# A change to a kernel

A Trainium2 kernel in raw Bass. Each change is traced through the code before it is run; then its result is given, and at the end why.

## The inputs

From the reference program:

~~~python
kernel_name = 'mk_gnn_preln_d4_gnn_r32_960b0e'
~~~

The reference program's inputs, by name, type and shape:

~~~text
x: float32 [3125, 64]
src: int32 [50000]
dst: int32 [50000]
edge_attr_32: float32 [50000, 32]
edge_type_16: int32 [50000]
edge_type_8: int32 [50000]
L0_gnn_weight: float32 [16, 64, 64]
L1_gnn_W_l: float32 [64, 64]
L1_gnn_b_l: float32 [64]
L1_gnn_W_r: float32 [64, 64]
L2_gnn_w1: float32 [160, 64]
L2_gnn_b1: float32 [64]
L2_gnn_w2: float32 [64, 64]
L2_gnn_b2: float32 [64]
L2_gnn_w3: float32 [128, 64]
L2_gnn_b3: float32 [64]
L2_gnn_w4: float32 [64, 64]
L2_gnn_b4: float32 [64]
L2_gnn_gamma: float32 [64]
L2_gnn_beta: float32 [64]
L3_gnn_rule_ids: int32 [4]
L3_gnn_W_r: float32 [8, 64, 64]
L3_gnn_Wq_w: float32 [64, 64]
L3_gnn_Wq_bias: float32 [64]
L3_gnn_Wk_w: float32 [192, 64]
L3_gnn_Wk_bias: float32 [64]
L3_gnn_rule_emb: float32 [32, 64]
L3_gnn_bias: float32 [64]
L3_gnn_ln_g: float32 [64]
L3_gnn_ln_b: float32 [64]
~~~

## The kernel

This version passes the check below. Parts that the changes do not touch are left out, as marked.

~~~python
import concourse.bass as bass
from concourse import mybir
from contextlib import ExitStack
P = 128
SG = 8
def network(nc, a, out, N, E):
    fp32, i32, bf16 = mybir.dt.float32, mybir.dt.int32, mybir.dt.bfloat16
    ALU, ACT = mybir.AluOpType, mybir.ActivationFunctionType
    AX = mybir.AxisListType.X
    PE_ = mybir.EngineType.PE
    SP_ = mybir.EngineType.SP
    D = a["x"].shape[1]
    ED = a["edge_attr_32"].shape[1]
    R0 = a["L0_gnn_weight"].shape[0]
    R3 = a["L3_gnn_W_r"].shape[0]
    NR = a["L3_gnn_rule_ids"].shape[0]
    TE = -(-E // P)
    TN = -(-N // P)
    SLOTS = -(-(TE + TN - 1) // (2 * SG)) * 2 * SG
    G = SLOTS // SG
    SC = -(-SLOTS // P)
    NT = TN + 1
    assert NT % 2 == 0 and SLOTS - (TE + TN - 1) <= 1 and G % 2 == 0
    M = NT // 2
    C = NT * D
    ELAST = E - (TE - 1) * P
    NLAST = N - (TN - 1) * P
    EPS = 1e-5
    ctx = ExitStack()
    with ctx:
        def sb(name, shape, dt=fp32):
            return ctx.enter_context(nc.sbuf_tensor(name, shape, dt))
# ... lines 33 to 37 left out
        dst_d = dram("dst_shifted", (TE + 1, P), i32)
        ea_d = dram("edge_attr_padded", (TE * P, ED))
# ... lines 40 to 44 left out
        W = D + 1
        PIECES = (16, 16, 12, 8)
        FIRST = [sum(PIECES[:c]) for c in range(len(PIECES))]
        START = [SG * f for f in FIRST]
# ... lines 49 to 65 left out
        ident = sb("ident", [P, P])
        ident_h = sb("ident_h", [P, P], bf16)
        iota_n = sb("iota_n", [P, P])
        iota_slot = sb("iota_slot", [P, SC])
# ... lines 70 to 72 left out
        zeros = sb("zeros", [P, 512])
        ones = sb("ones", [P, 1])
        fill_i = early(1, [2 * P], i32)
        zero_i = early(1, [P], i32)
        w0 = early(P, [R0, D])
# ... lines 78 to 81 left out
        w1c = early(P, [4, D])
        w2 = early(P, [D])
        w3b = early(D, [D])
        w4 = early(P, [D])
# ... lines 86 to 92 stand in the diff
                "L3_gnn_Wq_bias", "L3_gnn_Wk_bias", "L3_gnn_bias", "L3_gnn_ln_g", "L3_gnn_ln_b"]
        rows = sb("rows", [P, len(ROWS), D])
        rule_ids = sb("rule_ids", [NR, 1], i32)
        rule_rows = sb("rule_rows", [NR, D])
# ... lines 97 to 99 left out
        rel_key = sb("rel_key", [P, R3, D])
        def row(name, t0=0, t1=NT):
            return rows[:, ROWS.index(name), :].unsqueeze(1).broadcast_to([P, t1 - t0, D])
        dst_rows = early(P, [SC, P], i32)
        reach_i = sb("reach_i", [P, SC], i32)
        reach = sb("reach", [P, SC])
        slot_t = sb("slot_t", [P, SC])
        slot_n = sb("slot_n", [P, SC])
# ... lines 108 to 121 left out
        xs = sb("xs", [P, NT, D])
# ... lines 123 to 126 left out
        hT = uvT[:, 2 * C:3 * C].rearrange("p (m k) -> p m k", k=P)
        mean = sb("mean", [P, NT])
        var = sb("var", [P, NT])
        std = sb("std", [P, NT])
# ... lines 131 to 134 left out
        RING = 4
# ... lines 136 to 139 left out
        half = SG * P
# ... lines 141 to 145 left out
        stage = early(P, [4, R0 * D])
        base = sb("base", [P, SC * P])
        rule_e = sb("rule_e", [P, P, NR])
        pack = early(P, [SC, 4, P], i32)
        dprev = early(P, [SC, P], i32)
        dnext = early(P, [SC, P], i32)
        work = [early(P, [SC, P]) for _ in range(4)]
        drel_rows = early(P, [SC, P // 2]).bitcast(bf16)
        ps = ctx.enter_context(nc.psum_tensor("ps", [P, 4096], fp32))
        acc = ps[:, 0:2048]
        aux = ps[:, 2048:4096]
# ... lines 157 to 172 left out
        drop_b = sb("drop_b", [P, 1])
        rescale = sb("rescale", [P, NT])
        den = sb("den", [P, NT])
# ... lines 176 to 182 stand in the diff
        b23 = early(P, [D])
        mean_col = early(P, [1])
        pre = early(P, [NT, D + NR])
        pre2 = early(P, [NT, D])
        HALVES = ((0, 16), (16, NT))
        assert 8 < M <= 16 and M * P + 2 * NR * M <= 2048
        def pair(name):
            return paired[:, PAIRS.index(name), :]
        def part(x, t0, t1):
            return x[:, t0:t1, :]
        PITCH, SHIFT = 73, 3
# ... lines 194 to 200 left out
        def s(name):
            if name not in S:
                S[name] = sem(name)
            return S[name]
        for name in ("init", "const", "scratch", "x_in", "weights", "dst_in", "dve"):
            s(name)
        gat = [s(f"gathered{b}") for b in range(RING)]
# ... lines 208 to 214 stand in the diff
            word = nc.values_load(n_row[0:1, bass.ds(g, 1)], engines=[engine], min_val=0, max_val=(1 << (NBITS + SG - 1)) - 1,
                                  skip_runtime_bounds_check_because="counted on the chip from the destinations")
            n = [nc.snap(word & ((1 << NBITS) - 1), min_val=0, max_val=NT - 1)]
# ... lines 218 to 231 stand in the diff
                    step(RING * it + b, b, G)
            for b in range(RING):
                step(RING * (NB - 1) + b, b, RING - b)
        def landed(eng, l, g, b):
            eng.wait_ge(gat[b], (l * NB + 1) * PER + (g - b) * (PER // RING))
        BIG, FAR = 1e38, 2.0 ** 20
        def chunk(eng, c, step):
            n, first = PIECES[c], FIRST[c]
# ... lines 240 to 246 left out
        def summed(c, lg, left):
            if c == 0:
                return []
            if c == 1:
                return [lg]
            if c == 2:
                return [PIECES[0] + lg] if left > RING else [PIECES[0] + 8 + 2 * (lg - 8) + k for k in range(2)]
            return [FIRST[2] + lg]
        LATE = [FIRST[2] + PIECES[3] + k for k in range(PIECES[2] - PIECES[3])]
        assert PIECES == (16, 16, 12, 8) and sum(PIECES) == G and SC == 4 and RING == 4 and len(LATE) == 4
        NW = 0
        block = ctx.enter_context(nc.Block())
        PER = SG * 16
        WEIGHTS = []
        def weight(dst, src):
# ... lines 262 to 268 stand in the diff
            weight(pair("w1b")[hf, hf], a["L2_gnn_w1"][D:2 * D, :])
            weight(pair("w3a")[hf, hf], a["L2_gnn_w3"][0:D, :])
            weight(pair("wq")[hf, hf], a["L3_gnn_Wq_w"])
# ... lines 272 to 278 stand in the diff
        weight(b2_col, a["L2_gnn_b2"].unsqueeze(1))
        weight(bq_col, a["L3_gnn_Wq_bias"].unsqueeze(1))
        for j in range(4):
            weight(w1c[j * ED:(j + 1) * ED, j, :], a["L2_gnn_w1"][2 * D:2 * D + ED, :])
        for j, name in enumerate(ROWS):
            weight(rows[:, j, :], a[name].unsqueeze(0).broadcast_to([P, D]))
        weight(rule_ids[:], a["L3_gnn_rule_ids"].unsqueeze(1))
        NW = 16 * len(WEIGHTS)
        SCR = 16 * 13
# ... lines 288 to 311 stand in the diff
                sp.dma_start(table[bass.ds(n * P, P), :], stage[:, b, :]).then_inc(tab[b], 16)
            def tables_out(l, table):
                with sp.Fori(0, NT // 4) as it:
                    for b in range(4):
                        table_out(l, 4 * it + b, b, table)
# ... lines 317 to 322 stand in the diff
            sp.wait_ge(s("drel_out"), 16 * SC)
            for src_, table, signal, count in ((h[:], table1_d, "h", 3), (u, table2_d, "plain_table", 1)):
                for k, (t0, t1) in enumerate(HALVES):
                    sp.wait_ge(s(signal), count + k)
                    sp.dma_start(table[t0 * P:t1 * P, :].rearrange("(t p) d -> p t d", p=P), part(src_, t0, t1)).then_inc(s("plain_table_out"), 16)
            def ea_in(g, b):
                n = slot_tiles(SP_, g)
                t = [nc.snap(g * SG + j - n[j], min_val=0, max_val=TE - 1) for j in range(SG)]
                sp.wait_ge(s("eaT_ps"), g + 1)
                for j in range(SG):
                    sp.dma_start(ea[:, b, j * ED:(j + 1) * ED], ea_d[bass.ds(t[j] * P, P), :]).then_inc(eas[b], 16)
# ... lines 334 to 354 left out
        def _(pool):
            nc.gpsimd.iota(iota_n[:], pattern=[[1, P]], base=0, channel_multiplier=0, allow_small_or_imprecise_dtypes=True).then_inc(s("const"), 1)
            nc.gpsimd.iota(iota_tile[:], pattern=[[P, SC]], base=0, channel_multiplier=1, allow_small_or_imprecise_dtypes=True).then_inc(s("const"), 1)
            for c in range(SC):
                nc.gpsimd.iota(iota_slot[:, c:c + 1], pattern=[[1, 1]], base=START[c], channel_multiplier=1, allow_small_or_imprecise_dtypes=True).then_inc(s("const"), 1)
            nc.gpsimd.iota(iota_p[:], pattern=[[1, 1]], base=0, channel_multiplier=1, allow_small_or_imprecise_dtypes=True).then_inc(s("const"), 1)
            nc.gpsimd.iota(iota_node[:], pattern=[[P, NT]], base=0, channel_multiplier=1, allow_small_or_imprecise_dtypes=True).then_inc(s("const"), 1)
            nc.gpsimd.memset(ident[:], 0.0).then_inc(s("ident0"), 1)
# ... lines 363 to 365 left out
            pool.wait_ge(s("init"), INIT)
            dflat = dst_d.rearrange("t k -> (t k)")
            pool.dma_start(dflat[0:1].unsqueeze(0), fill_i[0:1, 0:1]).then_inc(s("scratch_fill"), 16)
            pool.dma_start(dflat[E + 1:(TE + 1) * P].unsqueeze(0), fill_i[0:1, 0:(TE + 1) * P - E - 1]).then_inc(s("scratch_fill"), 16)
# ... lines 370 to 384 stand in the diff
                    at_ = bass.IndirectOffsetOnAxis(ap=idx[:, g * SG + j:g * SG + j + 1], axis=0)
                    nc.gpsimd.indirect_dma_start(dest[:, b, j, :], None, table, at_).then_inc(gat[b], 16)
            pool.wait_ge(s("tables_made"), 1)
            for b in range(4):
                pool.wait_ge(tab[b], 16 * len(range(b, NT, 4)))
            for g in range(G):
# ... lines 391 to 396 stand in the diff
                    if g >= RING:
                        pool.wait_ge(s("used"), l * G + g - RING + 3)
                    gather(l, g, table[:, :], got1, idx1)
            for b in range(4):
# ... lines 401 to 407 stand in the diff
                gather(3, g, table3_d.rearrange("n (r d) -> (n r) d", d=2 * D), got3, idx3)
        @block.vector
        def _(dve):
            V = nc.vector
            chain = [0]
            def link(ins):
# ... lines 414 to 445 stand in the diff
            link(V.tensor_copy(n_words, n_slots[:, :, 0]))
            link(V.tensor_tensor(n_steps, n_slots[:, :, 1:SG], n_slots[:, :, 0:SG - 1], ALU.subtract))
# ... lines 448 to 453 stand in the diff
            link(V.scalar_tensor_tensor(work[0], src_, float(R0), t16, ALU.mult, ALU.add))
            link(V.tensor_copy(work[1], src_))
            link(V.scalar_tensor_tensor(work[2], src_, float(R3), t8, ALU.mult, ALU.add))
            for c in range(SC):
                link(V.tensor_scalar(work[3][:, c, :], dst_[:, c, :], slot_n128[:, c:c + 1], None, ALU.subtract))
            V.tensor_copy(drel_rows, work[3]).then_inc(s("work"), 1)
# ... lines 460 to 471 left out
            dve.sem_inc(s("tables_made"), 1)
            def segment_bounds():
# ... lines 474 to 479 left out
                dve.sem_inc(s("bounds"), 1)
                dve.wait_ge(s("bounds_ps"), 1)
                V.tensor_reduce(low_T[:], aux[0:2 * SC, 1024:1024 + P], AX, ALU.min).then_inc(s("bounds"), 1)
# ... lines 483 to 485 left out
                link(V.tensor_tensor(carried[:], low_b[:, 0], low_b[:, 1], ALU.is_lt))
                link(V.tensor_scalar(low_b[:, 0], low_b[:, 0], FAR, None, ALU.add))
                for c in range(1, SC):
                    link(V.tensor_scalar(held[:, 0, c - 1, :], iota_node[:], low_b[:, 0, c:c + 1], carried[:, c:c + 1], ALU.is_equal, ALU.mult))
# ... lines 490 to 517 stand in the diff
                last.then_inc(s("oh"), 1)
            def onehots_T(k, g, b):
                dve.wait_ge(drows[b], (k * G // 2 + 1) * 16 + (g - b) * 8)
                V.tensor_scalar(ohT[:, b], drow[:, b], iota_p[:, 0:1], None, ALU.is_equal).then_inc(s("ohT"), 1)
            def three_parts(x, rest, cols, signal):
                link(V.tensor_copy(qn[:, 0, :, cols], x))
# ... lines 524 to 546 stand in the diff
                        g = 2 * it + b
                        dve.wait_ge(s("used"), l * G + g + 1)
                        onehots(g, b)
            segment_bounds()
            dve.sem_inc(s("ohT"), 2)
# ... lines 552 to 558 left out
            def blocks(name, ps_):
                for q in range(2):
                    hf = slice(q * D, (q + 1) * D)
# ... lines 562 to 584 left out
            for q in range(2):
                hf = slice(q * D, (q + 1) * D)
# ... lines 587 to 594 left out
            for q in range(2):
                hf = slice(q * D, (q + 1) * D)
                link(V.memset(pair("centre")[hf, hf], -1.0 / D))
            link(V.tensor_tensor(pair("centre"), pair("centre"), ident[:], ALU.add))
# ... lines 599 to 651 left out
            V.tensor_copy(part(u, t0, t1), part(tiles(acc), t0, t1)).then_inc(s("u"), 1)
            for k, (t0, t1) in enumerate(HALVES):
                dve.wait_ge(s("node_mm"), 13 + k)
                V.tensor_tensor(part(v, t0, t1), part(tiles(acc), t0, t1), part(pre2, t0, t1), ALU.add).then_inc(s("silu_in"), 1)
            for k, (t0, t1) in enumerate(HALVES):
                dve.wait_ge(s("node_mm"), 15 + k)
                V.tensor_tensor(part(v, t0, t1), part(tiles(acc), t0, t1), part(h, t0, t1), ALU.add).then_inc(s("centred"), 1)
            deviation(lambda: link(V.tensor_tensor(v, v, row("L2_gnn_gamma"), ALU.mult)))
            for t0, t1 in HALVES:
                link(V.tensor_tensor(part(v, t0, t1), part(v, t0, t1), each(std, t0, t1), ALU.mult))
# ... lines 662 to 670 stand in the diff
            three_parts(pre, pre, slice(0, D + NR), "qn")
            def before3(g, b):
                dve.wait_ge(s("qr_ps"), g + 1)
                onehots_T(1, g, b)
            def score(g, lg, b):
# ... lines 676 to 683 left out
            def weights_of(w, b):
                dve.wait_ge(s("used"), 3 * G + w + 1)
                for j in range(SG):
                    last = V.tensor_scalar(oh[:, b % 2, j, :], iota_n[:], drel[:, bass.ds(w * SG + j, 1)], base[:, bass.ds(w * SG + j, 1)], ALU.is_equal, ALU.mult)
# ... lines 688 to 762 left out
        def _(act):
            A = nc.scalar
            roots, moved, squares = [0], [0], [0]
            def root():
                for t0, t1 in HALVES:
                    squares[0] += 1
                    act.wait_ge(s("centred"), squares[0])
                    A.activation(part(u, t0, t1), part(v, t0, t1), ACT.Square).then_inc(s("squared"), 1)
                roots[0] += 1
                act.wait_ge(s("var"), roots[0])
                A.activation(std[:], var[:], ACT.Sqrt).then_inc(s("std"), 1)
            def take_transposed(dest):
                for m in range(0, M, 4):
                    n = min(4, M - m)
# ... lines 777 to 795 stand in the diff
            for k, (t0, t1) in enumerate(HALVES):
                act.wait_ge(s("elu_in"), 1 + k)
                A.activation(part(v, t0, t1), part(v, t0, t1), ACT.Exp).then_inc(s("elu_exp"), 1)
            root()
            take_transposed(hT)
            def take_ea(g, b):
                act.wait_ge(s("eaT_ps"), g + 3)
                act.wait_ge(s("eb_ps"), g + 1)
                A.copy(eaT[:, b % 2], tp[b % 2][:, 0:2 * P].rearrange("p (q k) -> p q k", q=2)).then_inc(s("eaT_sb"), 1)
# ... lines 805 to 815 left out
            A.copy(part(u, t0, t1), part(tiles(acc), t0, t1)).then_inc(s("u_second"), 1)
            take_transposed(uT)
            for k, (t0, t1) in enumerate(HALVES):
                act.wait_ge(s("silu_in"), 1 + k)
                A.activation(part(u, t0, t1), part(v, t0, t1), ACT.Silu).then_inc(s("silu_out"), 1)
            take_transposed(uT)
# ... lines 822 to 828 stand in the diff
                    if c >= 2:
                        act.wait_ge(s("used"), 3 * G + g - 2 * PIECES[0] + 3)
                    A.copy(values[:, bass.ds(START[c] % (2 * P) + lg * SG, SG), 0:D], got3[:, b, :, 0:D]).then_inc(s("values"), 1)
                return step
            for c in range(SC):
# ... lines 834 to 836 left out
                if c:
                    A.activation(drop[:], drop[:], ACT.Exp, scale=float(D) ** -0.5).then_inc(s("drop"), 1)
                A.activation(prob[:, 0:n, :], prob[:, 0:n, :], ACT.Exp, scale=float(D) ** -0.5).then_inc(s("exp_out"), 1)
            root()
        @block.tensor
        def _(pe):
            T = nc.tensor
            moved, mms = [0], [0]
            pe.sem_inc(s("used"), 2)
            pe.sem_inc(s("eaT_ps"), 2)
            pe.sem_inc(s("eb_ps"), 2)
            pe.sem_inc(s("qr_ps"), 2)
# ... lines 849 to 865 stand in the diff
                        pe.wait_ge(*ready[m > 0])
                    if moved[0] >= 2:
                        pe.wait_ge(s("T_sb"), moved[0] - 1)
                    for j in range(m, min(M, m + 4)):
                        last = T.transpose(tp[moved[0] % 2][:, (j - m) * P:(j - m + 1) * P], part(src, 2 * j, 2 * j + 2).rearrange("p t d -> p (t d)"), ident[:])
                    last.then_inc(s("T_ps"), 1)
                    moved[0] += 1
            def node_products(dest, lhs, w, more=None):
                for k, (t0, t1) in enumerate(HALVES):
                    pe.wait_ge(s("T_sb"), moved[0] - (2, 0)[k])
                    for m in range(t0 // 2, t1 // 2):
                        last = T.matmul(dest[:, m * P:(m + 1) * P], lhs[:, m, :], w, start=True, stop=True)
                        if more is not None:
                            last = T.matmul(dest[:, M * P + 2 * NR * m:M * P + 2 * NR * (m + 1)], lhs[:, m, :], more, start=True, stop=True)
                    last.then_inc(s("node_mm"), 1)
            def both(name, count):
                return (s(name), count), (s(name), count + 1)
# ... lines 883 to 898 stand in the diff
                    T.matmul(acc[:, 512 * c:512 * c + 512], zeros[:, 0:P], zeros[:], start=True, stop=True, skip_group_check=True)
            def sum_into_nodes(b, n, rows_, counts=False):
                for j in range(SG):
                    last = T.matmul(acc[:, bass.ds(n[j] * D, D)], oh[:, b, j, :], rows_[:, j, :], start=False, stop=True, skip_group_check=True)
                    if counts:
                        last = T.matmul(acc[:, bass.ds(n[j] + C, 1)], oh[:, b, j, :], ones[:], start=False, stop=True, skip_group_check=True)
                last.then_inc(s("used"), 1)
            def gathered_sums(l):
                def step(g, b, left):
                    n = slot_tiles(PE_, g)
                    pe.wait_ge(s("oh"), l * G + g + 1)
# ... lines 910 to 920 stand in the diff
            pe.wait_ge(s("n_row"), 1)
            clear_sums()
            pe.wait_ge(s("bounds"), 1)
            for e, (t, k) in enumerate(((open_s, P - 1), (open_e, 0))):
                for c in range(SC):
                    T.transpose(aux[0:1, (e * SC + c) * P:(e * SC + c + 1) * P], t[:, c, k:k + 1], ident[:])
            T.transpose(aux[0:2 * SC, 1024:1024 + P], lows[:], ident[:]).then_inc(s("bounds_ps"), 1)
            pe.wait_ge(s("bounds"), 2)
            T.matmul(aux[:, 1536:1536 + 2 * SC], low_T[:].broadcast_to([2 * SC, P]), ident[0:2 * SC, 0:2 * SC], start=True, stop=True).then_inc(s("bounds_ps"), 1)
            gathered_sums(0)
# ... lines 931 to 936 stand in the diff
            T.transpose(aux[:, 256:256 + P], pair("wq"), ident[:])
            pe.wait_ge(s("rule_rows"), 16)
            T.matmul(aux[0:D, 1024:1024 + NR], rule_rows[:], ident[0:NR, 0:NR], start=True, stop=True)
            pe.wait_ge(s("rel_sum"), 1)
            for r in range(R3):
                last = T.matmul(aux[:, 512 + r * D:512 + (r + 1) * D], rel_sum[0:D, r:r + 1].broadcast_to([D, P]), wk2[:], start=True, stop=True)
            last.then_inc(s("prep_ps"), 1)
# ... lines 944 to 966 left out
            def ea_T(g, b):
                pe.wait_ge(eas[b % 2], PER + (g - b % 2) * (PER // 2))
# ... lines 969 to 976 stand in the diff
                    T.matmul(eb[b % 2][:, 256 * q:256 * q + 256], eaT[:, b % 2, q, :], w1c.rearrange("p s d -> p (s d)"), start=True, stop=False, skip_group_check=True)
                    for j in range(4 * q, 4 * q + 4):
                        for part in range(3):
# ... lines 980 to 998 stand in the diff
            node_transposes(u, *both("silu_out", 1))
# ... lines 1000 to 1013 stand in the diff
                    for j in range(4):
                        dest = qr_ps[2 * (b % 2) + q][:, j * (D + NR):(j + 1) * (D + NR)]
                        for part in range(3):
# ... lines 1017 to 1024 stand in the diff
                    last = T.matmul(acc[:, bass.ds(n[j] * PITCH + SHIFT, W)], oh[:, b % 2, j, :], values[:, bass.ds(lw * SG + j, 1), :].rearrange("p s d -> p (s d)"),
                                    start=False, stop=True, skip_group_check=True)
# ... lines 1027 to 1035 stand in the diff
                late = LATE if c == 3 else []
                pe.wait_ge(s("scored"), 2 + FIRST[c] + PIECES[c])
                T.transpose(room[0][0:n, 0:P], base[:, START[c]:START[c] + n], ident[:]).then_inc(s("sm_ps"), 1)
# ... lines 1039 to 1042 left out
                T.transpose(room[2][0:1, 0:n], back[0:n, 0:1], ident[0:n, 0:n]).then_inc(s("sm_ps"), 1)
# ... lines 1044 to 1068 left out
def kernel(**inputs):
# ... lines 1070 to 1075 left out
    N, E = arrays["x"].shape[0], arrays["src"].shape[0]
# ... lines 1077 to 1079 left out
~~~

## The check

Each version is built for the chip and then run in the instruction-level simulator with its race detector on. The run must end, and the outputs must be finite and agree with the reference within bounds. A version can fail by a data race, a semaphore race, a deadlock, NaN or inf, wrong values, a read of memory that it has not written, or a refusal by the build. The simulator fills memory that was never written with NaN and refuses most reads of bytes that still belong to an earlier tile.

## Change 1, to the kernel above

~~~diff
--- before.py
+++ after.py
@@ -86,7 +86,6 @@
         b2_col = early(D, [1])
         bq_col = early(D, [1])
         wr3 = sb("wr3", [P, R3, D])
-        wk1 = sb("wk1", [P, D])
         wk2 = sb("wk2", [D, D])
         wk3 = sb("wk3", [D, 2, D])
         ROWS = ["L1_gnn_b_l", "L2_gnn_b1", "L2_gnn_b3", "L2_gnn_b4", "L2_gnn_gamma", "L2_gnn_beta",
@@ -176,7 +175,7 @@
         prob = flat[:, 2 * P * W:2 * P * W + P * NR].rearrange("p (s r) -> p s r", r=NR)
         prob_m = flat[:, 2 * P * W + P * NR:2 * P * W + 2 * P * NR].rearrange("p (s r) -> p s r", r=NR)
         assert 2 * P * W + 2 * P * NR <= SLOTS * D
-        PAIRS = ("w1a", "w1b", "w3a", "wq", "wl", "wr", "w23", "w4", "centre")
+        PAIRS = ("wk1", "w1a", "w1b", "w3a", "wq", "wl", "wr", "w23", "w4", "centre")
         paired = early(P, [len(PAIRS), P])
         wqk = early(P, [2 * NR])
         bqk = early(P, [NR])
@@ -208,7 +207,7 @@
         drows = [s("drow_in0"), s("drow_in1")]
         eas = [s("ea_in0"), s("ea_in1")]
         tab = [s(f"table_out{b}") for b in range(4)]
-        INIT = 12
+        INIT, INIT_W = 5, 4
         NB = G // RING
         assert G % RING == 0
         def slot_tiles(engine, g):
@@ -218,14 +217,7 @@
             for j in range(SG - 1):
                 n.append(nc.snap(n[-1] + ((word >> (NBITS + j)) & 1), min_val=0, max_val=NT - 1))
             return n
-        def tables(eng, l, half):
-            for b in range(4):
-                half(l, 0, b, l == 0)
-            with eng.Fori(1, NT // 4) as it:
-                for b in range(4):
-                    half(l, it, b)
-            for n in range(NT // 4 * 4, NT):
-                half(l, n // 4, n % 4)
+        EARLY, AHEAD = 6, 18
         def groups(eng, step):
             with eng.Fori(0, NB - 1) as it:
                 for b in range(RING):
@@ -262,7 +254,6 @@
             WEIGHTS.append((dst, src))
         for q in range(2):
             hf = slice(q * D, (q + 1) * D)
-            weight(w0[hf], a["L0_gnn_weight"].rearrange("r i o -> i r o"))
             weight(wl_rows[:, q, :], a["L1_gnn_W_l"])
             weight(wr_rows[:, q, :], a["L1_gnn_W_r"])
             weight(pair("w1a")[hf, hf], a["L2_gnn_w1"][0:D, :])
@@ -272,7 +263,7 @@
             weight(w2[hf], a["L2_gnn_w2"])
             weight(w4[hf], a["L2_gnn_w4"])
             weight(wr3[hf], a["L3_gnn_W_r"].rearrange("r i o -> i r o"))
-            weight(wk1[hf], a["L3_gnn_Wk_w"][0:D, :])
+            weight(pair("wk1")[hf, hf], a["L3_gnn_Wk_w"][0:D, :])
             weight(wk3[:, q, :], a["L3_gnn_Wk_w"][2 * D:3 * D, :])
         weight(wk2[:], a["L3_gnn_Wk_w"][D:2 * D, :])
         weight(w3b, a["L2_gnn_w3"][D:2 * D, :])
@@ -288,24 +279,22 @@
         @block.sync
         def _(sp):
             full = (TE - 1) * P
+            sp.dma_start(xs[:, 0:TN - 1, :], a["x"][0:(TN - 1) * P, :].rearrange("(t p) d -> p t d", p=P)).then_inc(s("x_in"), 16)
+            sp.wait_ge(s("xs_clear"), 1)
+            sp.dma_start(xs[0:NLAST, TN - 1, :], a["x"][(TN - 1) * P:N, :]).then_inc(s("x_in"), 16)
+            sp.dma_start(dst_rows[:, 0:SC - 1, :], a["dst"][0:(SC - 1) * P * P].rearrange("(c p k) -> p c k", p=P, k=P)).then_inc(s("dst_in"), 16)
             sp.wait_ge(s("init"), INIT)
-            sp.dma_start(dst_rows[:, 0:SC - 1, :], a["dst"][0:(SC - 1) * P * P].rearrange("(c p k) -> p c k", p=P, k=P)).then_inc(s("dst_in"), 16)
             sp.dma_start(dst_rows[0:TE - 1 - (SC - 1) * P, SC - 1, :],
                          a["dst"][(SC - 1) * P * P:full].rearrange("(p k) -> p k", k=P)).then_inc(s("dst_in"), 16)
+            dflat = dst_d.rearrange("t k -> (t k)")
+            sp.dma_start(dflat[1:E + 1].rearrange("(p k) -> p k", k=E // 16), a["dst"].rearrange("(p k) -> p k", k=E // 16)).then_inc(s("scratch"), 16)
             for j, name in enumerate(("src", "dst", "edge_type_16", "edge_type_8")):
                 sp.dma_start(pack_d[0:TE - 1, j * P:(j + 1) * P], a[name][0:full].rearrange("(t k) -> t k", k=P)).then_inc(s("scratch"), 16)
                 sp.dma_start(pack_d[TE - 1:TE, j * P:j * P + ELAST], a[name][full:E].unsqueeze(0)).then_inc(s("scratch"), 16)
             for j, f in enumerate((zero_i, fill_i, zero_i, zero_i)):
                 sp.dma_start(pack_d[TE - 1:TE, j * P + ELAST:(j + 1) * P], f[0:1, 0:P - ELAST]).then_inc(s("scratch"), 16)
-            dflat = dst_d.rearrange("t k -> (t k)")
-            sp.dma_start(dflat[1:E + 1].rearrange("(p k) -> p k", k=E // 16), a["dst"].rearrange("(p k) -> p k", k=E // 16)).then_inc(s("scratch"), 16)
-            sp.wait_ge(s("init"), INIT)
-            sp.dma_start(xs[:, 0:TN - 1, :], a["x"][0:(TN - 1) * P, :].rearrange("(t p) d -> p t d", p=P)).then_inc(s("x_in"), 16)
-            sp.dma_start(xs[0:NLAST, TN - 1, :], a["x"][(TN - 1) * P:N, :]).then_inc(s("x_in"), 16)
-            for d, w in WEIGHTS:
-                sp.dma_start(d, w).then_inc(s("weights"), 16)
-            sp.dma_start(ea_d[0:E, :].rearrange("(p k) d -> p (k d)", p=16), a["edge_attr_32"].rearrange("(p k) d -> p (k d)", p=16)).then_inc(s("ea_scratch"), 16)
-            sp.dma_start(ea_d[E:TE * P, :].rearrange("n d -> (n d)").unsqueeze(0), zeros[0:1, :].unsqueeze(1).broadcast_to([1, (TE * P - E) * ED // 512, 512])).then_inc(s("ea_scratch"), 16)
+            for q in range(2):
+                sp.dma_start(w0[q * D:(q + 1) * D], a["L0_gnn_weight"].rearrange("r i o -> i r o")).then_inc(s("w0_in"), 16)
             def table_out(l, n, b, table):
                 sp.wait_ge(s("tabA"), NT * l + n + 1)
                 sp.wait_ge(s("tabB"), NT * l + n + 1)
@@ -317,6 +306,11 @@
                 for n in range(NT // 4 * 4, NT):
                     table_out(l, n, n % 4, table)
             tables_out(0, table0_d)
+            sp.wait_ge(s("init_w"), INIT_W)
+            for d, w in WEIGHTS:
+                sp.dma_start(d, w).then_inc(s("weights"), 16)
+            sp.dma_start(ea_d[0:E, :].rearrange("(p k) d -> p (k d)", p=16), a["edge_attr_32"].rearrange("(p k) d -> p (k d)", p=16)).then_inc(s("ea_scratch"), 16)
+            sp.dma_start(ea_d[E:TE * P, :].rearrange("n d -> (n d)").unsqueeze(0), zeros[0:1, :].unsqueeze(1).broadcast_to([1, (TE * P - E) * ED // 512, 512])).then_inc(s("ea_scratch"), 16)
             sp.wait_ge(s("work"), 1)
             for c in range(SC):
                 sp.dma_start(drel_d[START[c]:START[c] + ROWS_OF[c], :], drel_rows[0:ROWS_OF[c], c, :]).then_inc(s("drel_out"), 16)
@@ -370,15 +364,13 @@
             pool.wait_ge(s("scratch_fill"), 32)
             pool.wait_ge(s("scratch"), SCR)
             pool.wait_ge(s("slot_t"), 1)
+            pool.wait_ge(s("pack_clear"), 1)
             for c in range(SC):
                 n = min(P, SLOTS - START[c])
                 at_ = bass.IndirectOffsetOnAxis(ap=slot_ti[0:n, c:c + 1], axis=0)
                 nc.gpsimd.indirect_dma_start(pack[0:n, c, :, :].rearrange("p a k -> p (a k)"), None, pack_d[:, :], at_).then_inc(s("packed"), 16)
                 nc.gpsimd.indirect_dma_start(dprev[0:n, c, :], None, dst_d[:, :], at_).then_inc(s("packed"), 16)
                 nc.gpsimd.indirect_dma_start(dnext[0:n, c, :], None, dst_d[:, :], at_, element_offset=2).then_inc(s("packed"), 16)
-            pool.wait_ge(s("weights"), NW)
-            nc.gpsimd.indirect_dma_start(rule_rows[:], None, a["L3_gnn_rule_emb"][:, :],
-                                         bass.IndirectOffsetOnAxis(ap=rule_ids[:, 0:1], axis=0)).then_inc(s("rule_rows"), 16)
             def gather(l, g, table, dest, idx):
                 b = g % RING
                 for j in range(SG):
@@ -391,6 +383,9 @@
                 if g >= RING:
                     pool.wait_ge(s("used"), g - RING + 3)
                 gather(0, g, table0_d.rearrange("n (r d) -> (n r) d", d=D), got1, idx0)
+            pool.wait_ge(s("weights"), NW)
+            nc.gpsimd.indirect_dma_start(rule_rows[:], None, a["L3_gnn_rule_emb"][:, :],
+                                         bass.IndirectOffsetOnAxis(ap=rule_ids[:, 0:1], axis=0)).then_inc(s("rule_rows"), 16)
             for l, table in ((1, table1_d), (2, table2_d)):
                 pool.wait_ge(s("plain_table_out"), 32 * l)
                 for g in range(G):
@@ -401,7 +396,7 @@
                 pool.wait_ge(tab[b], 32 * len(range(b, NT, 4)))
             for g in range(G):
                 if g == RING - 1:
-                    pool.wait_ge(s("node_mm"), 18)
+                    pool.wait_ge(s("node_mm"), 20)
                 if g >= RING:
                     pool.wait_ge(s("scored"), g - RING + 3)
                     pool.wait_ge(s("values"), g - RING + 1)
@@ -414,32 +409,62 @@
                 chain[0] += 1
                 ins.then_inc(s("dve"), 1)
                 dve.wait_ge(s("dve"), chain[0])
-            V.memset(zeros[:], 0.0).then_inc(s("init"), 1)
-            V.memset(ones[:], 1.0).then_inc(s("init"), 1)
+            V.memset(xs[:, TN - 1:NT, :], 0.0).then_inc(s("xs_clear"), 1)
             V.memset(fill_i[:], -1).then_inc(s("init"), 1)
             V.memset(zero_i[:], 0).then_inc(s("init"), 1)
-            V.memset(xs[:, TN - 1:NT, :], 0.0).then_inc(s("init"), 1)
-            V.memset(w1c[:], 0.0).then_inc(s("init"), 1)
-            V.memset(paired, 0.0).then_inc(s("init"), 1)
-            V.memset(wqk, 0.0).then_inc(s("init"), 1)
-            V.memset(pack[:, SC - 1, :, :], 0).then_inc(s("init"), 1)
+            V.memset(dst_rows[:, SC - 1, :], 0).then_inc(s("init"), 1)
             V.memset(dprev[:, SC - 1, :], 0).then_inc(s("init"), 1)
             V.memset(dnext[:, SC - 1, :], 0).then_inc(s("init"), 1)
-            V.memset(dst_rows[:, SC - 1, :], 0).then_inc(s("init"), 1)
-            link(V.memset(base[:, SLOTS:], 0.0))
+            def stage_free(eng, l, n):
+                before = l * len(range(n % 4, NT, 4)) + n // 4
+                if before:
+                    eng.wait_ge(tab[n % 4], 16 * before)
+            def table_half(n):
+                dve.wait_ge(s("tab_ps"), n + 1)
+                stage_free(dve, 0, n)
+                V.tensor_copy(stage[:, n % 4, 0:512], acc[:, (n % 2) * 1024:(n % 2) * 1024 + 512]).then_inc(s("tabA"), 1)
+            sums, squares = [0], [0]
+            def centred(x, t0, t1):
+                link(V.tensor_reduce(mean[:, t0:t1], part(x, t0, t1), AX, ALU.add))
+                link(V.tensor_scalar(mean[:, t0:t1], mean[:, t0:t1], 1.0 / D, None, ALU.mult))
+                V.tensor_tensor(part(v, t0, t1), part(x, t0, t1), mean[:, t0:t1].unsqueeze(2).broadcast_to([P, t1 - t0, D]), ALU.subtract).then_inc(s("centred"), 1)
+            def deviation(between=None):
+                for t0, t1 in HALVES:
+                    squares[0] += 1
+                    dve.wait_ge(s("squared"), squares[0])
+                    link(V.tensor_reduce(var[:, t0:t1], part(u, t0, t1), AX, ALU.add))
+                V.tensor_scalar(var[:], var[:], 1.0 / D, EPS, ALU.mult, ALU.add).then_inc(s("var"), 1)
+                sums[0] += 1
+                if between:
+                    between()
+                dve.wait_ge(s("std"), sums[0])
+                link(V.reciprocal(std[:], std[:]))
+            def each(x, t0, t1):
+                return x[:, t0:t1].unsqueeze(2).broadcast_to([P, t1 - t0, D])
+            def rectified():
+                deviation()
+                for t0, t1 in HALVES:
+                    V.scalar_tensor_tensor(part(h, t0, t1), part(v, t0, t1), 0.0, each(std, t0, t1), ALU.max, ALU.mult).then_inc(s("h"), 1)
+            dve.wait_ge(s("x_in"), 32)
+            centred(xs, *HALVES[0])
             dve.wait_ge(s("dst_in"), 32)
             dve.wait_ge(s("const"), 9)
             link(V.tensor_scalar(reach_i[:], dst_rows[:, :, P - 1], 7, None, ALU.arith_shift_right))
             link(V.tensor_tensor(reach[:], reach_i[:], iota_tile[:], ALU.add))
             link(V.tensor_scalar(slot_t[:], iota_tile[:], float(TE - 1), 1e6, ALU.is_ge, ALU.mult))
             V.tensor_tensor(reach[:], reach[:], slot_t[:], ALU.add).then_inc(s("reach"), 1)
+            centred(xs, *HALVES[1])
+            rectified()
+            link(V.memset(pack[:, SC - 1, :, :], 0))
+            dve.sem_inc(s("pack_clear"), 1)
             dve.wait_ge(s("reach_row"), 1)
-            link(V.tensor_copy(ident_h[:], ident[:]))
             for c in range(SC):
-                link(V.tensor_scalar(work[0][:, :, :].rearrange("p c k -> p (c k)"), aux[:, 0:SC * P], iota_slot[:, c:c + 1], None, ALU.is_lt, ALU.add, accum_out=slot_t[:, c:c + 1]))
+                link(V.tensor_scalar(work[0][:, :, :].rearrange("p c k -> p (c k)"), aux[:, 1024:1024 + SC * P], iota_slot[:, c:c + 1], None, ALU.is_lt, ALU.add, accum_out=slot_t[:, c:c + 1]))
             link(V.tensor_copy(slot_ti[:], slot_t[:]))
             link(V.tensor_tensor(slot_n[:], iota_slot[:], slot_t[:], ALU.subtract))
             V.tensor_scalar(slot_n128[:], slot_n[:], float(P), None, ALU.mult).then_inc(s("slot_t"), 1)
+            for n in range(EARLY):
+                table_half(n)
             dve.wait_ge(s("rows_ps"), 1)
             n_ps = aux[0:1, 512:512 + SLOTS].rearrange("o (g j) -> o g j", j=SG)
             link(V.tensor_copy(n_slots, n_ps))
@@ -448,6 +473,13 @@
             for j in range(SG - 1):
                 link(V.scalar_tensor_tensor(n_words, n_steps[:, :, j], float(1 << (NBITS + j)), n_words, ALU.mult, ALU.add))
             V.tensor_copy(n_row[:], n_words).then_inc(s("n_row"), 1)
+            V.memset(zeros[:], 0.0).then_inc(s("init_w"), 1)
+            V.memset(ones[:], 1.0)
+            V.memset(w1c[:], 0.0).then_inc(s("init_w"), 1)
+            V.memset(paired, 0.0).then_inc(s("init_w"), 1)
+            V.memset(wqk, 0.0).then_inc(s("init_w"), 1)
+            V.memset(base[:, SLOTS:], 0.0)
+            link(V.tensor_copy(ident_h[:], ident[:]))
             dve.wait_ge(s("packed"), 16 * 3 * SC)
             dve.wait_ge(s("slot_t"), 1)
             src_, dst_, t16, t8 = (pack[:, :, j, :] for j in range(4))
@@ -490,28 +522,6 @@
                 link(V.tensor_scalar(held[:, 1], held[:, 0], -1.0, 1.0, ALU.mult, ALU.add))
                 link(V.memset(carry_f[:], -BIG))
                 link(V.memset(carry_b[:], -BIG))
-            sums, squares = [0], [0]
-            def centred(x, t0, t1):
-                link(V.tensor_reduce(mean[:, t0:t1], part(x, t0, t1), AX, ALU.add))
-                link(V.tensor_scalar(mean[:, t0:t1], mean[:, t0:t1], 1.0 / D, None, ALU.mult))
-                V.tensor_tensor(part(v, t0, t1), part(x, t0, t1), mean[:, t0:t1].unsqueeze(2).broadcast_to([P, t1 - t0, D]), ALU.subtract).then_inc(s("centred"), 1)
-            def deviation(between=None):
-                for t0, t1 in HALVES:
-                    squares[0] += 1
-                    dve.wait_ge(s("squared"), squares[0])
-                    link(V.tensor_reduce(var[:, t0:t1], part(u, t0, t1), AX, ALU.add))
-                V.tensor_scalar(var[:], var[:], 1.0 / D, EPS, ALU.mult, ALU.add).then_inc(s("var"), 1)
-                sums[0] += 1
-                if between:
-                    between()
-                dve.wait_ge(s("std"), sums[0])
-                link(V.reciprocal(std[:], std[:]))
-            def each(x, t0, t1):
-                return x[:, t0:t1].unsqueeze(2).broadcast_to([P, t1 - t0, D])
-            def rectified():
-                deviation()
-                for t0, t1 in HALVES:
-                    V.scalar_tensor_tensor(part(h, t0, t1), part(v, t0, t1), 0.0, each(std, t0, t1), ALU.max, ALU.mult).then_inc(s("h"), 1)
             def onehots(g, b):
                 for j in range(SG):
                     last = V.tensor_scalar(oh[:, b, j, :], iota_n[:], drel[:, bass.ds(g * SG + j, 1)], None, ALU.is_equal)
@@ -524,23 +534,9 @@
                 link(V.tensor_tensor(rest, x, qn[:, 0, :, cols], ALU.subtract))
                 link(V.tensor_copy(qn[:, 1, :, cols], rest))
                 V.tensor_tensor(qn[:, 2, :, cols], rest, qn[:, 1, :, cols], ALU.subtract).then_inc(s(signal), 1)
-            dve.wait_ge(s("x_in"), 32)
-            for t0, t1 in HALVES:
-                centred(xs, t0, t1)
-            rectified()
-            evens = [0]
-            def table_half(l, q, b, first=False):
-                n = 4 * q + b
-                dve.wait_ge(s("tab_ps"), NT * l + n + 1)
-                if not first:
-                    dve.wait_ge(tab[b], 16 * (l * len(range(b, NT, 4)) + q))
-                if l == 0:
-                    V.tensor_copy(stage[:, b, 0:512], acc[:, (b % 2) * 1024:(b % 2) * 1024 + 512]).then_inc(s("tabA"), 1)
-                else:
-                    V.tensor_tensor(stage[:, b, :].rearrange("p (r q d) -> p r q d", q=2, d=D)[:, :, 1, :],
-                                    acc[:, (b % 2) * 1024 + 512:(b % 2) * 1024 + 512 + D].unsqueeze(1).broadcast_to([P, R3, D]),
-                                    rel_key[:], ALU.add).then_inc(s("tabA"), 1)
-            tables(dve, 0, table_half)
+            dve.wait_ge(s("tabA"), AHEAD)
+            for n in range(AHEAD, NT):
+                table_half(n)
             def simple_loop(l):
                 with dve.Fori(0, G // 2) as it:
                     for b in range(2):
@@ -662,9 +658,13 @@
                 link(V.tensor_tensor(part(xs, t0, t1), part(xs, t0, t1), part(v, t0, t1), ALU.add))
                 centred(xs, t0, t1)
             rectified()
-            tables(dve, 1, table_half)
-            for k, (t0, t1) in enumerate(HALVES):
-                dve.wait_ge(s("node_mm"), 17 + k)
+            for n in range(NT):
+                dve.wait_ge(s("node_mm"), 17 + (n >= HALVES[1][0]))
+                stage_free(dve, 1, n)
+                V.tensor_tensor(stage[:, n % 4, :].rearrange("p (r q d) -> p r q d", q=2, d=D)[:, :, 1, :],
+                                aux[:, n * D:(n + 1) * D].unsqueeze(1).broadcast_to([P, R3, D]), rel_key[:], ALU.add).then_inc(s("tabA"), 1)
+            for k, (t0, t1) in enumerate(HALVES):
+                dve.wait_ge(s("node_mm"), 19 + k)
                 link(V.tensor_tensor(pre[:, t0:t1, 0:D], part(tiles(aux), t0, t1), row("L3_gnn_Wq_bias", t0, t1), ALU.add))
             link(V.tensor_tensor(pre[:, :, D:D + NR], aux[:, M * P:M * P + NT * NR].rearrange("p (t r) -> p t r", r=NR),
                                  bqk.unsqueeze(1).broadcast_to([P, NT, NR]), ALU.add))
@@ -777,19 +777,21 @@
                     act.wait_ge(s("T_ps"), moved[0] + 1)
                     A.copy(dest[:, m:m + n, :], tp[moved[0] % 2][:, 0:n * P].rearrange("p (m k) -> p m k", m=n)).then_inc(s("T_sb"), 1)
                     moved[0] += 1
-            def table_half(l, q, b, first=False):
-                n = 4 * q + b
-                act.wait_ge(s("tab_ps"), NT * l + n + 1)
-                if not first:
-                    act.wait_ge(tab[b], 16 * (l * len(range(b, NT, 4)) + q))
-                if l == 0:
-                    A.copy(stage[:, b, 512:1024], acc[:, (b % 2) * 1024 + 512:(b % 2) * 1024 + 1024]).then_inc(s("tabB"), 1)
-                else:
-                    A.copy(stage[:, b, :].rearrange("p (r q d) -> p r q d", q=2, d=D)[:, :, 0, :],
-                           acc[:, (b % 2) * 1024:(b % 2) * 1024 + 512].rearrange("p (r d) -> p r d", d=D)).then_inc(s("tabB"), 1)
+            def stage_free(l, n):
+                before = l * len(range(n % 4, NT, 4)) + n // 4
+                if before:
+                    act.wait_ge(tab[n % 4], 16 * before)
             root()
             take_transposed(hT)
-            tables(act, 0, table_half)
+            for n in range(NT):
+                act.wait_ge(s("tab_ps"), n + 1)
+                stage_free(0, n)
+                at_ = (n % 2) * 1024
+                if n == EARLY:
+                    act.wait_ge(s("tabA"), EARLY)
+                if EARLY <= n < AHEAD:
+                    A.copy(stage[:, n % 4, 0:512], acc[:, at_:at_ + 512]).then_inc(s("tabA"), 1)
+                A.copy(stage[:, n % 4, 512:1024], acc[:, at_ + 512:at_ + 1024]).then_inc(s("tabB"), 1)
             root()
             take_transposed(hT)
             take_transposed(uT)
@@ -822,7 +824,11 @@
             root()
             root()
             take_transposed(hT)
-            tables(act, 1, table_half)
+            for n in range(NT):
+                act.wait_ge(s("tab_ps"), NT + n + 1)
+                stage_free(1, n)
+                A.copy(stage[:, n % 4, :].rearrange("p (r q d) -> p r q d", q=2, d=D)[:, :, 0, :],
+                       acc[:, (n % 4) * 512:(n % 4) * 512 + 512].rearrange("p (r d) -> p r d", d=D)).then_inc(s("tabB"), 1)
             def step3(c):
                 def step(g, lg, b, left):
                     landed(act, 3, g, b)
@@ -849,17 +855,8 @@
             pe.wait_ge(s("const"), 9)
             pe.wait_ge(s("reach"), 1)
             for c in range(SC):
-                last = T.matmul(aux[:, c * P:(c + 1) * P], reach[:, c:c + 1].broadcast_to([P, P]), ident[:], start=True, stop=True)
+                last = T.matmul(aux[:, 1024 + c * P:1024 + (c + 1) * P], reach[:, c:c + 1].broadcast_to([P, P]), ident[:], start=True, stop=True)
             last.then_inc(s("reach_row"), 1)
-            pe.wait_ge(s("slot_t"), 1)
-            for c in range(SC):
-                last = T.transpose(aux[0:1, 512 + START[c]:512 + START[c] + P], slot_n[:, c:c + 1], ident[:])
-            last.then_inc(s("rows_ps"), 1)
-            pe.wait_ge(s("work"), 1)
-            for j in range(4):
-                for c in range(SC):
-                    last = T.transpose(aux[:, 512 * j + START[c]:512 * j + START[c] + P], work[j][:, c, :], ident[:])
-                last.then_inc(s("work_T"), 1)
             def node_transposes(src, *ready):
                 for m in range(0, M, 4):
                     if m in (0, HALVES[1][0] // 2):
@@ -883,16 +880,17 @@
             def table_ps(l, n):
                 hf = slice((n % 2) * D, (n % 2) * D + D)
                 lhs = hT[hf, n // 2, :]
-                if l or n >= 2:
-                    pe.wait_ge(s("tabA"), NT * l + n - 1)
-                    pe.wait_ge(s("tabB"), NT * l + n - 1)
-                at_ = (n % 2) * 1024
                 if l == 0:
+                    if n >= 2:
+                        pe.wait_ge(s("tabA"), n - 1)
+                        pe.wait_ge(s("tabB"), n - 1)
+                    at_ = (n % 2) * 1024
                     for r in range(2):
                         last = T.matmul(acc[:, at_ + 512 * r:at_ + 512 * r + 512], lhs, w0[hf].rearrange("p r d -> p (r d)")[:, 512 * r:512 * r + 512], start=True, stop=True)
                 else:
-                    T.matmul(acc[:, at_:at_ + 512], lhs, wr3[hf].rearrange("p r d -> p (r d)"), start=True, stop=True)
-                    last = T.matmul(acc[:, at_ + 512:at_ + 512 + D], lhs, wk1[hf], start=True, stop=True)
+                    if n >= 4:
+                        pe.wait_ge(s("tabB"), NT + n - 3)
+                    last = T.matmul(acc[:, (n % 4) * 512:(n % 4) * 512 + 512], lhs, wr3[hf].rearrange("p r d -> p (r d)"), start=True, stop=True)
                 last.then_inc(s("tab_ps"), 1)
             def clear_sums():
                 for c in range(4):
@@ -910,11 +908,23 @@
                     landed(pe, l, g, b)
                     sum_into_nodes(b % 2, n, got1[:, b], counts=(l == 0))
                 groups(pe, step)
-            pe.wait_ge(s("tables_made"), 1)
-            pe.wait_ge(s("weights"), NW)
             node_transposes(h[:], *both("h", 1))
             pe.wait_ge(s("T_sb"), moved[0])
-            for n in range(NT):
+            pe.wait_ge(s("w0_in"), 32)
+            for n in range(EARLY):
+                table_ps(0, n)
+            pe.wait_ge(s("slot_t"), 1)
+            for c in range(SC):
+                last = T.transpose(aux[0:1, 512 + START[c]:512 + START[c] + P], slot_n[:, c:c + 1], ident[:])
+            last.then_inc(s("rows_ps"), 1)
+            for n in range(EARLY, AHEAD - 2):
+                table_ps(0, n)
+            pe.wait_ge(s("work"), 1)
+            for j in range(4):
+                for c in range(SC):
+                    last = T.transpose(aux[:, 512 * j + START[c]:512 * j + START[c] + P], work[j][:, c, :], ident[:])
+                last.then_inc(s("work_T"), 1)
+            for n in range(AHEAD - 2, NT):
                 table_ps(0, n)
             pe.wait_ge(s("tabA"), NT)
             pe.wait_ge(s("tabB"), NT)
@@ -931,6 +941,7 @@
             node_transposes(h[:], *both("h", 3))
             clear_sums()
             pe.wait_ge(s("T_sb"), moved[0])
+            pe.wait_ge(s("weights"), NW)
             for q, rows_ in enumerate((wl_rows, wr_rows)):
                 T.transpose(aux[:, q * D:(q + 1) * D], rows_[:].rearrange("o q i -> o (q i)"), ident[0:D, 0:D])
             T.transpose(aux[0:D, 128:128 + P], w2, ident[:])
@@ -969,8 +980,7 @@
                 for q in range(2):
                     last = T.transpose(tp[b % 2][:, q * P:(q + 1) * P], ea[:, b % 2, q * P:(q + 1) * P], ident[:])
                 last.then_inc(s("eaT_ps"), 1)
-            def edges2(g, b):
-                n = slot_tiles(PE_, g)
+            def edges2(g, b, n):
                 pe.wait_ge(s("ohT"), g + 3)
                 pe.wait_ge(s("eaT_sb"), g + 1)
                 for q in range(2):
@@ -980,19 +990,21 @@
                             last = T.matmul(eb[b % 2][:, j * D:(j + 1) * D], ohT[:, b % 2, j, :], qn[:, part, bass.ds(n[j], 1), 0:D].rearrange("p t d -> p (t d)"), start=False, stop=True, skip_group_check=True)
                 last.then_inc(s("eb_ps"), 1)
             def step2(g, b, left):
+                n = slot_tiles(PE_, g)
+                if left > 1:
+                    n_next = slot_tiles(PE_, g + 1)
                 if left > 2:
                     pe.wait_ge(s("eaT_sb"), g + 1)
                     ea_T(g + 2, b + 2)
                 if left > 1:
                     pe.wait_ge(s("edge_sum"), g + 1)
-                    edges2(g + 1, b + 1)
-                n = slot_tiles(PE_, g)
+                    edges2(g + 1, b + 1, n_next)
                 pe.wait_ge(s("oh"), 2 * G + g + 1)
                 pe.wait_ge(s("silu"), g + 1)
                 sum_into_nodes(b % 2, n, msg[:, b % 2])
             ea_T(0, 0)
             ea_T(1, 1)
-            edges2(0, 0)
+            edges2(0, 0, slot_tiles(PE_, 0))
             groups(pe, step2)
             node_transposes(u, (s("u"), 3), (s("u_second"), 1))
             node_products(acc, uT, pair("w23"))
@@ -1000,14 +1012,14 @@
             node_products(acc, uT, pair("w4"))
             node_transposes(h[:], *both("h", 7))
             pe.wait_ge(s("T_sb"), moved[0])
+            node_products(aux, hT, pair("wk1"))
             for n in range(NT):
                 table_ps(1, n)
+            pe.wait_ge(s("tabA"), 2 * NT)
             node_products(aux, hT, pair("wq"), more=wqk)
-            pe.wait_ge(s("tabA"), 2 * NT)
             pe.wait_ge(s("tabB"), 2 * NT)
             pe.wait_ge(s("qn"), 2)
-            def query(g, b):
-                n = slot_tiles(PE_, g)
+            def query(g, b, n):
                 pe.wait_ge(s("scored"), g + 1)
                 pe.wait_ge(s("ohT"), G + g + 3)
                 for q in range(2):
@@ -1017,8 +1029,8 @@
                             last = T.matmul(dest, ohT[:, b % 2, 4 * q + j, :], qn[:, part, bass.ds(n[4 * q + j], 1), :].rearrange("p t d -> p (t d)"),
                                             start=(part == 0), stop=(part == 2))
                 last.then_inc(s("qr_ps"), 1)
-            def weigh(w, lw, b):
-                n = slot_tiles(PE_, w)
+            def weigh(w, lw, b, n=None):
+                n = n or slot_tiles(PE_, w)
                 pe.wait_ge(s("oh"), 3 * G + w + 1)
                 pe.wait_ge(s("values"), w + 1)
                 for j in range(SG):
@@ -1027,9 +1039,11 @@
                 last.then_inc(s("used"), 1)
             def step3(c):
                 def step(g, lg, b, left):
-                    query(g, b)
-                    for k, w in enumerate(summed(c, lg, left)):
-                        weigh(w, w if c < 3 else w - 2 * PIECES[0], b if c != 2 or left > RING else k)
+                    n = slot_tiles(PE_, g)
+                    earlier = [(w, slot_tiles(PE_, w)) for w in summed(c, lg, left)]
+                    query(g, b, n)
+                    for k, (w, n_w) in enumerate(earlier):
+                        weigh(w, w if c < 3 else w - 2 * PIECES[0], b if c != 2 or left > RING else k, n_w)
                 return step
             def mix(c):
                 n = ROWS_OF[c]
~~~

### Trace

1. The diff in order.
- `wk1` leaves its own tensor and becomes the first of ten `PAIRS`. `INIT` becomes 5 and `INIT_W` 4. `tables` goes; `EARLY, AHEAD = 6, 18`.
- SP: x, dst and w0 load first, on `x_in`, `dst_in` and `w0_in`. WEIGHTS and `ea_d` move behind `tables_out(0)`.
- Pool: new wait on `pack_clear`; the `rule_rows` gather moves behind the layer 0 gathers; `node_mm` 18 becomes 20.
- DVE: memsets are reordered, the layer norm runs early, and the reach row is read at `aux` 1024. Table halves 0..5 and 18.. of layer 0 stay here. Layer 1 reads `aux[:, n * D:...]`.
- ACT: halves 6..17 of `tabA`, and all of `tabB`.
- PE: reach row to bank 6, table matmuls interleaved with `rows_ps` and `work_T`, layer 1 tables on four `acc` banks, and slot registers loaded earlier.

2. Sizes. `PIECES` sums to 52, so SLOTS = 416. The assertions give NT even, with 8 < M <= 16. NT = 26 serves as the worked example, with M = 13.

3. Do the init counts close? `init` is raised by `fill_i`, `zero_i`, `dst_rows`, `dprev` and `dnext`: 5. `init_w` is raised by `zeros`, `w1c`, `paired` and `wqk`: 4. SP takes `dst_rows[:, 0:SC - 1]` with no wait, and the memset touches only column SC-1. The first x DMA covers tiles 0..TN-2, the memset TN-1 onward, and the second DMA waits for `xs_clear`. `x_in` totals 32 and `dst_in` 32. `scratch` gets 1 + 8 + 4 = 13 increments, equal to `SCR`.

4. `ones` and the tail of `base` have no increment now. PE reads `zeros` in `clear_sums` and `ones` later. The printed `n_row` wait comes before those memsets in DVE order, so it does not cover them. PE also waits `tabA >= NT` first, whose last increments are DVE halves 18.., issued after the memsets and after the `link` on `ident_h`. The Trainium skill calls the VectorE queue strict FIFO. SP reads `zeros` behind `init_w`. Covered.

5. `pack`: the memset is linked, then `pack_clear` is raised, and Pool waits for it before the gathers. `dprev` and `dnext` are covered by `init`.

6. Can `tabA`, raised by two engines, be met by the wrong increments? DVE raises 1..6. ACT executes `act.wait_ge(s("tabA"), EARLY)` before its first, so it raises 7..18. DVE executes `dve.wait_ge(s("tabA"), AHEAD)` before n = 18. Each handover is ordered, so every value has one meaning.

7. Layer 0 by hand. n = 0, 1: PE writes banks 0-1 and 2-3 without a wait. n = 2 waits for both at 1. n = 6 waits for 5, given by DVE after `slot_t`. n = 16 waits for 15, given by ACT. n = 18 waits for 17, n = 19 for 18. DVE at 18 waits `tab[2] >= 64`, four writes from n = 2, 6, 10, 14. The last, n = 25, waits `tab[1] >= 96`. A slot's next DMA needs both halves: `tabB` always comes from ACT after `stage_free`, and the writer of `tabA` waits too. Two DMAs never share a `tab` semaphore in flight.

8. Is there a cycle? PE after n = 5 waits for `slot_t`, which needs `reach_row`, given earlier. Before n = 16 PE waits for `work`, which needs `packed`; its SP inputs are issued before `tables_out(0)`. DVE's `rows_ps` follows PE's sixth table, which needs `tabA` up to 4 only, and DVE has given 6. Weights follow `tables_out(0)`; Pool waits for them after its layer 0 gathers, PE after the third `h`, and neither holds SP's tables. The `work_T` readers are left out (460 to 471), so a weights wait there cannot be seen.

9. Does early use of `aux` collide? The reach row is in bank 6 (`aux` 1024:1536), read by DVE after `rectified` while PE may already transpose h into `tp`. The `tp` definition is among the left-out lines; the Trainium skill says a shared bank and quadrant raises `PSUM_COLLISION`. Moving the row off 0:512 is consistent with `tp` in the lower banks, but the bank of `tp` is not printed. `rows_ps` in bank 5 follows `pe.wait_ge(s("T_sb"), moved[0])`, so ACT has left `tp`. `work_T` covers all banks only after `work`, which follows DVE's read of `n_ps`.

10. PE lost `tables_made`. Its next writes to `aux` after `work_T` are in the bounds part, behind `bounds`, which DVE raises after `tables_made`. Also `tabA >= NT` needs DVE halves issued after it. Closed.

11. Layer 1. `node_products(aux, hT, pair("wk1"))` raises `node_mm` to 17 and 18. With a block-diagonal weight the columns of product m are tiles 2m and 2m+1, so tile n sits at n*D. DVE waits 17 for n < 16 (banks 4-5) and 18 beyond, while PE writes banks 6-7 for the second half. Table n goes to `acc` bank n % 4; n = 4 waits `tabB >= NT + 1`, which is entry 0 copied; n = 25 waits NT + 22, entries through 21. `wq` overwrites `aux` only after `tabA >= 2 * NT`. Its counts are 19 and 20, matching DVE and Pool. `stage_free(1, 0)` asks 16 * 7, all of layer 0.

12. `pair("wk1")` is cleared, then loaded on both diagonal blocks behind `init_w`, and PE waited for `NW`. Pool's first three `got3` gathers may overlay early buffers; they wait for all of `tab`, which follows the `wk1` products. `paired` grows by 512 bytes per partition while 256 leave; the early region's limit is not printed.

13. `rule_rows` is gathered after `NW`, and PE waits for 16 before use. The three-layer ordering on Pool has no return path to PE's wait, since the gathers of layer 0 need only `used`.

14. Registers: step 2 holds 16 slot values, and step 3 in its tail up to 24 on PE. The Trainium skill does not say the register limit. The values come from `n_row`, which never changes after its write, so early loading leaves them right. `edges2(0, 0, ...)` and `weigh` receive the matching tile lists.

15. Is early h safe? hT is now written while `pack` and `work` live. `hT` lies at 2C:3C of `uvT`; whether `early` shares bytes with it is left out. `pre` in `early` coexists with hT later, which speaks for separate bytes.

16. Weighing: no printed line gives a fault. The riskiest new access is the bank 6 read beside the early transposes, whose closing line is hidden; the two-engine `tabA` is closed by the `EARLY` and `AHEAD` waits. The forecast is a pass, with remaining doubt on hidden aliasing and registers.

Verdict before the run: it passes the check (chance of passing: 73 in 100).

### Result

The version passed the check. It also gave the right result on a Trainium2 chip.

## Why change 1 passed

A near version failed with a semaphore race:

~~~text
SemaphoreRace: DVE (I-6110) increments semaphore 120:tabA from 14 to 15 and is not ordered after PE (I-9656)'s wait for it >= 14, which can be met by Activation (I-8999) (incremented it to 14) and also by this update: on hardware the wait may pass after either.
~~~

From that version to this one (the hunks that bear on the fault; 5 others are left out):

~~~diff
--- before.py
+++ after.py
@@ -218,5 +218,5 @@
                 n.append(nc.snap(n[-1] + ((word >> (NBITS + j)) & 1), min_val=0, max_val=NT - 1))
             return n
-        AHEAD = 14
+        EARLY, AHEAD = 6, 18
         def groups(eng, step):
             with eng.Fori(0, NB - 1) as it:
@@ -409,27 +410,18 @@
                 ins.then_inc(s("dve"), 1)
                 dve.wait_ge(s("dve"), chain[0])
+            V.memset(xs[:, TN - 1:NT, :], 0.0).then_inc(s("xs_clear"), 1)
             V.memset(fill_i[:], -1).then_inc(s("init"), 1)
             V.memset(zero_i[:], 0).then_inc(s("init"), 1)
             V.memset(dst_rows[:, SC - 1, :], 0).then_inc(s("init"), 1)
-            V.memset(xs[:, TN - 1:NT, :], 0.0).then_inc(s("init"), 1)
             V.memset(dprev[:, SC - 1, :], 0).then_inc(s("init"), 1)
             V.memset(dnext[:, SC - 1, :], 0).then_inc(s("init"), 1)
-            dve.wait_ge(s("dst_in"), 32)
-            dve.wait_ge(s("const"), 9)
-            link(V.tensor_scalar(reach_i[:], dst_rows[:, :, P - 1], 7, None, ALU.arith_shift_right))
-            link(V.tensor_tensor(reach[:], reach_i[:], iota_tile[:], ALU.add))
-            link(V.tensor_scalar(slot_t[:], iota_tile[:], float(TE - 1), 1e6, ALU.is_ge, ALU.mult))
-            V.tensor_tensor(reach[:], reach[:], slot_t[:], ALU.add).then_inc(s("reach"), 1)
-            link(V.memset(pack[:, SC - 1, :, :], 0))
-            dve.sem_inc(s("pack_clear"), 1)
-            dve.wait_ge(s("reach_row"), 1)
-            for c in range(SC):
-                link(V.tensor_scalar(work[0][:, :, :].rearrange("p c k -> p (c k)"), aux[:, 0:SC * P], iota_slot[:, c:c + 1], None, ALU.is_lt, ALU.add, accum_out=slot_t[:, c:c + 1]))
-            link(V.tensor_copy(slot_ti[:], slot_t[:]))
-            link(V.tensor_tensor(slot_n[:], iota_slot[:], slot_t[:], ALU.subtract))
-            V.tensor_scalar(slot_n128[:], slot_n[:], float(P), None, ALU.mult).then_inc(s("slot_t"), 1)
-            dve.wait_ge(s("rows_ps"), 1)
-            n_ps = aux[0:1, 512:512 + SLOTS].rearrange("o (g j) -> o g j", j=SG)
-            link(V.tensor_copy(n_slots, n_ps))
+            def stage_free(eng, l, n):
+                before = l * len(range(n % 4, NT, 4)) + n // 4
+                if before:
+                    eng.wait_ge(tab[n % 4], 16 * before)
+            def table_half(n):
+                dve.wait_ge(s("tab_ps"), n + 1)
+                stage_free(dve, 0, n)
+                V.tensor_copy(stage[:, n % 4, 0:512], acc[:, (n % 2) * 1024:(n % 2) * 1024 + 512]).then_inc(s("tabA"), 1)
             sums, squares = [0], [0]
             def centred(x, t0, t1):
@@ -455,7 +447,26 @@
                     V.scalar_tensor_tensor(part(h, t0, t1), part(v, t0, t1), 0.0, each(std, t0, t1), ALU.max, ALU.mult).then_inc(s("h"), 1)
             dve.wait_ge(s("x_in"), 32)
-            for t0, t1 in HALVES:
-                centred(xs, t0, t1)
+            centred(xs, *HALVES[0])
+            dve.wait_ge(s("dst_in"), 32)
+            dve.wait_ge(s("const"), 9)
+            link(V.tensor_scalar(reach_i[:], dst_rows[:, :, P - 1], 7, None, ALU.arith_shift_right))
+            link(V.tensor_tensor(reach[:], reach_i[:], iota_tile[:], ALU.add))
+            link(V.tensor_scalar(slot_t[:], iota_tile[:], float(TE - 1), 1e6, ALU.is_ge, ALU.mult))
+            V.tensor_tensor(reach[:], reach[:], slot_t[:], ALU.add).then_inc(s("reach"), 1)
+            centred(xs, *HALVES[1])
             rectified()
+            link(V.memset(pack[:, SC - 1, :, :], 0))
+            dve.sem_inc(s("pack_clear"), 1)
+            dve.wait_ge(s("reach_row"), 1)
+            for c in range(SC):
+                link(V.tensor_scalar(work[0][:, :, :].rearrange("p c k -> p (c k)"), aux[:, 1024:1024 + SC * P], iota_slot[:, c:c + 1], None, ALU.is_lt, ALU.add, accum_out=slot_t[:, c:c + 1]))
+            link(V.tensor_copy(slot_ti[:], slot_t[:]))
+            link(V.tensor_tensor(slot_n[:], iota_slot[:], slot_t[:], ALU.subtract))
+            V.tensor_scalar(slot_n128[:], slot_n[:], float(P), None, ALU.mult).then_inc(s("slot_t"), 1)
+            for n in range(EARLY):
+                table_half(n)
+            dve.wait_ge(s("rows_ps"), 1)
+            n_ps = aux[0:1, 512:512 + SLOTS].rearrange("o (g j) -> o g j", j=SG)
+            link(V.tensor_copy(n_slots, n_ps))
             link(V.tensor_copy(n_words, n_slots[:, :, 0]))
             link(V.tensor_tensor(n_steps, n_slots[:, :, 1:SG], n_slots[:, :, 0:SG - 1], ALU.subtract))
@@ -524,12 +535,7 @@
                 link(V.tensor_copy(qn[:, 1, :, cols], rest))
                 V.tensor_tensor(qn[:, 2, :, cols], rest, qn[:, 1, :, cols], ALU.subtract).then_inc(s(signal), 1)
-            def stage_free(eng, l, n):
-                before = l * len(range(n % 4, NT, 4)) + n // 4
-                if before:
-                    eng.wait_ge(tab[n % 4], 16 * before)
+            dve.wait_ge(s("tabA"), AHEAD)
             for n in range(AHEAD, NT):
-                dve.wait_ge(s("tab_ps"), n + 1)
-                stage_free(dve, 0, n)
-                V.tensor_copy(stage[:, n % 4, 0:512], acc[:, (n % 2) * 1024:(n % 2) * 1024 + 512]).then_inc(s("tabA"), 1)
+                table_half(n)
             def simple_loop(l):
                 with dve.Fori(0, G // 2) as it:
@@ -782,5 +788,7 @@
                 stage_free(0, n)
                 at_ = (n % 2) * 1024
-                if n < AHEAD:
+                if n == EARLY:
+                    act.wait_ge(s("tabA"), EARLY)
+                if EARLY <= n < AHEAD:
                     A.copy(stage[:, n % 4, 0:512], acc[:, at_:at_ + 512]).then_inc(s("tabA"), 1)
                 A.copy(stage[:, n % 4, 512:1024], acc[:, at_ + 512:at_ + 1024]).then_inc(s("tabB"), 1)
~~~

The place where this could most easily have broken is `tabA`, which two engines now raise. DVE gives 1 to 6, Activation 7 to 18, and DVE gives the rest. Two waits in the code keep each value to one meaning. Activation runs `act.wait_ge(s("tabA"), EARLY)` at n = 6, before its first increment. DVE runs `dve.wait_ge(s("tabA"), AHEAD)` before its loop from 18. Activation's increments otherwise follow its own queue.

The near version had `AHEAD = 14`, with Activation raising the first 14 and DVE entering `range(AHEAD, NT)` without a wait on `tabA`. DVE's copy for n = 14 needed `tab_ps` at 15. PE's table 14 needs only `tabA` at 13, so nothing ordered DVE behind Activation's 14th increment. Its `stage_free` asked only for `tab[2]` at 48, the writes of n = 2, 6 and 10.

PE's wait for 14, before table 15, could therefore be met by either engine. The message names this: DVE (I-6110) raising 14 to 15, against Activation (I-8999) and PE (I-9656). DVE's increment would be safe if it were ordered after the wait that it could also meet, or after the increments that this wait counted; here it was ordered after neither. The added waits do not order it after PE's wait; at each handover they order the new raiser's first increment after the old raiser's last, so PE's wait is already met before the new increment comes.

The trace in hindsight. The forecast was right. Step 6 decided it: it quotes both the Activation wait and the DVE wait, and gives the counts 1..6 and 7..18, and DVE's wait before n = 18, correctly.

Step 3 is false in "with no wait": the `dst_rows` DMA follows `sp.wait_ge(s("xs_clear"), 1)` on SP; it only lacks the `init` wait. Step 11 is false in "all of layer 0": 16 * 7 on `tab[0]` counts only the seven writes of slot 0 out of 26, in the trace's example, and the write of n = 25 comes after them on `tab[1]`. Step 13 is false in "need only `used`": Pool also waits for `tables_made` and for all four `tab` semaphores before the layer 0 gathers.

Steps 9, 12 and 15 rested on left-out definitions of `tp`, `early` and `uvT`. Step 8 could not see the `work_T` readers, and step 14 had no register limit. The simulator result settles these for this build; the separate chip run gave the right result.

To carry over. When a counting semaphore that one engine raised is split between two engines, check at each handover that the new raiser's first increment is ordered after the last increment of the old one, for example by a wait for that count, or after the waits that it could also meet. A wait on another semaphore, such as `tab_ps` here, may trail by one.
